# A change to a kernel

A Trainium2 kernel in Tile. Each change is traced through the code before it is run; then its result is given, and at the end why.

## The inputs

The reference program's inputs, by name, type and shape:

~~~text
x: float32 [8, 256, 512]
ctx_2048: float32 [8, 256, 512]
g_xattn: float32 [2]
g_ffn: float32 [2]
L0_xattn_w: float32 [512]
L0_xattn_u: float32 [512]
L0_ffn_W1: float32 [2048, 512]
L0_ffn_W2: float32 [512, 2048]
L0_ffn_W3: float32 [2048, 512]
L1_xattn_time_decay: float32 [512]
L1_xattn_time_first: float32 [512]
L1_ffn_gate_w: float32 [8, 512]
L1_ffn_w1: float32 [8, 1024, 512]
L1_ffn_w2: float32 [8, 512, 1024]
L1_ffn_w3: float32 [8, 1024, 512]
~~~

## The kernel

This version passes the check below.

~~~python
from contextlib import ExitStack
import concourse.bass as bass
import concourse.tile as tile
from concourse import mybir
from concourse._compat import with_exitstack
from concourse.masks import make_identity
FP = mybir.dt.float32
U32 = mybir.dt.uint32
I32 = mybir.dt.int32
AF = mybir.ActivationFunctionType
ALU = mybir.AluOpType
AX = mybir.AxisListType
PSUM = bass.MemoryType.PSUM
DRAM = bass.MemoryType.DRAM
P = 128
T = 256
NS = 8
NT = NS * T
NB = T // P
D = 512
DC = D // P
TG = 512
NG = 4
H0 = 2048
HH = 1024
KC = HH // P
NE = 8
EPS = 1e-5
NEG = -1e38
JITTER2 = 0.02
MOST = 69.0
PARTS = ((0, 256), (256, 384))
CAP = 640
EARLY = (0, 1)
ROW = D + 4
NOBODY = 60000.0
@with_exitstack
def flamingo_kernel(
    ctx: ExitStack,
    tc: tile.TileContext,
    xT: bass.AP,
    ctxT: bass.AP,
    g_xattn: bass.AP,
    g_ffn: bass.AP,
    w0: bass.AP,
    u0: bass.AP,
    W1T: bass.AP,
    W2T: bass.AP,
    W3T: bass.AP,
    td1: bass.AP,
    tf1: bass.AP,
    gateT: bass.AP,
    w1T: bass.AP,
    w2T: bass.AP,
    w3T: bass.AP,
    had: bass.AP,
    out: bass.AP,
):
    nc = tc.nc
    const = ctx.enter_context(tc.tile_pool(name="const", bufs=1))
    wts = ctx.enter_context(tc.tile_pool(name="wts", bufs=2))
    work = ctx.enter_context(tc.tile_pool(name="work", bufs=2))
    small = ctx.enter_context(tc.tile_pool(name="small", bufs=2))
    dram = ctx.enter_context(tc.tile_pool(name="dram", bufs=1, space=DRAM))
    ps_gl = ctx.enter_context(tc.tile_pool(name="ps_gl", bufs=3, space=PSUM))
    ps_o = ctx.enter_context(tc.tile_pool(name="ps_o", bufs=3, space=PSUM))
    ps_st = ctx.enter_context(tc.tile_pool(name="ps_st", bufs=2, space=PSUM))
    def v4(name):
        return work.tile([P, DC, T], FP, tag="v4", name=name, bufs=11)
    def u2(shape, name):
        return work.tile(shape, FP, tag="u2", name=name, bufs=16)
    def h1(width, name):
        return work.tile([P, width], FP, tag="h1", name=name, bufs=18)
    def flat(ap):
        return ap.rearrange("p a t -> p (a t)")
    queue = dram.tile([NE * NT, ROW], FP, name="queue")
    x_in = xT.rearrange("(c p) t -> p c t", p=P)
    ctx_in = ctxT.rearrange("(c p) t -> p c t", p=P)
    x = {}
    def load_x(s):
        x[s] = v4(f"x{s}")
        nc.sync.dma_start(out=x[s], in_=x_in[:, :, s * T : (s + 1) * T])
    def load_ctx(l, s):
        t = v4(f"c{l}_{s}")
        nc.sync.dma_start(out=t, in_=ctx_in[:, :, s * T : (s + 1) * T])
        return t
    def load_w13(src1, src3, name):
        a = wts.tile([P, DC, HH], FP, tag="w1", name=f"w1_{name}")
        b = wts.tile([P, DC, HH], FP, tag="w3", name=f"w3_{name}")
        nc.sync.dma_start(out=a, in_=src1.rearrange("(c p) h -> p c h", p=P))
        nc.sync.dma_start(out=b, in_=src3.rearrange("(c p) h -> p c h", p=P))
        return a, b
    def load_w2(src, name):
        a = wts.tile([P, KC, D], FP, tag="w2", name=f"w2_{name}")
        nc.sync.dma_start(out=a, in_=src.rearrange("(k p) d -> p k d", p=P))
        return a
    def load_const(src, shape, name):
        t = const.tile(shape, FP, tag=name, name=name)
        nc.scalar.dma_start(out=t, in_=src)
        return t
    load_x(0)
    first_ctx = load_ctx(0, 0)
    w2h = [wts.tile([P, KC, D], FP, tag="w2", name=f"w2_{n}") for n in "ab"]
    turned = dram.tile([H0, D], FP, name="turned")
    def by_kj(ap, i):
        return ap.rearrange("(k j i) d -> i k j d", j=8, i=16)[i]
    for i in range(16):
        nc.sync.dma_start(out=w2h[i // KC][:, i % KC, :], in_=by_kj(W2T, i))
    wcol = [load_const(w0, [P, DC], "w0c"), load_const(td1, [P, DC], "w1c")]
    ucol = [load_const(u0, [P, DC], "u0c"), load_const(tf1, [P, DC], "u1c")]
    tgx = load_const(g_xattn.partition_broadcast(P), [P, 2], "tgx")
    tgf = load_const(g_ffn.partition_broadcast(P), [P, 2], "tgf")
    hadm = load_const(had, [P, P], "hadm")
    gate = load_const(gateT, [P, DC, NE], "gate")
    w13 = [load_w13(W1T[:, :HH], W3T[:, :HH], "a")]
    def constant(shape, name, dt=FP):
        return const.tile(shape, dt, tag=name, name=name)
    mean_m = constant([P, P], "mean_m")
    nc.vector.memset(mean_m, 1.0 / D)
    ones = constant([P, P], "ones")
    nc.vector.memset(ones, 1.0)
    mhalf = constant([P, 1], "mhalf")
    nc.vector.memset(mhalf, -0.5)
    ident = constant([P, P], "ident")
    make_identity(nc, ident)
    before = constant([P, P], "before")
    nc.gpsimd.affine_select(
        out=before, in_=ones, compare_op=ALU.is_gt, fill=0.0, base=0,
        pattern=[[1, P]], channel_multiplier=-1,
    )
    rank = constant([P, NE], "rank")
    home = constant([P, NE], "home")
    for e in range(NE):
        nc.vector.memset(rank[:, e : e + 1], float(NE - e))
        nc.vector.memset(home[:, e : e + 1], float(e * NT))
    token_i = constant([P, NT // P], "token_i", I32)
    nc.gpsimd.iota(token_i, pattern=[[P, NT // P]], base=0, channel_multiplier=1)
    token = constant([P, NT // P], "token")
    nc.vector.tensor_copy(token, token_i)
    taken = constant([P, NB, NE], "taken")
    nc.vector.memset(taken, 0.0)
    empty = constant([P, 1, ROW], "empty")
    nc.gpsimd.memset(empty[:, :, :D], 0.0)
    nc.gpsimd.memset(empty[:, :, D:], NOBODY)
    def clear_queues():
        for e in range(NE):
            nc.sync.dma_start(
                out=queue[e * NT : e * NT + CAP, :].rearrange("(b p) d -> p b d", p=P),
                in_=empty.to_broadcast([P, CAP // P, ROW]),
            )
            yield
    had16 = constant([P, P], "had16")
    nc.vector.tensor_tensor(had16, hadm, hadm[:, 112:113].to_broadcast([P, P]), ALU.mult)
    for base, sign in ((0, 1), (15, -1)):
        nc.gpsimd.affine_select(
            out=had16, in_=had16, compare_op=ALU.is_ge, fill=0.0, base=base,
            pattern=[[-16 * sign, 8], [0, 16]], channel_multiplier=sign,
        )
    nc.scalar.activation(tgx, tgx, AF.Tanh)
    nc.scalar.activation(tgf, tgf, AF.Tanh)
    tgf_half = constant([P, 1], "tgf_half")
    nc.vector.tensor_scalar(tgf_half, tgf[:, 1:2], 0.5, None, ALU.mult)
    nc.scalar.activation(wcol[1], wcol[1], AF.Exp)
    nc.vector.tensor_scalar(wcol[1], wcol[1], -1.0, None, ALU.mult)
    decay = constant([P, DC], "decay")
    nc.scalar.activation(decay, wcol[1], AF.Exp)
    less = constant([P, DC], "less")
    nc.vector.tensor_scalar(less, ucol[1], -1.0, 0.0, ALU.mult, ALU.min)
    more_u = constant([P, DC], "more_u")
    nc.vector.tensor_scalar(more_u, ucol[1], 0.0, None, ALU.min)
    nw0 = constant([P, DC], "nw0")
    nc.vector.tensor_scalar(nw0, wcol[0], -1.0, None, ALU.mult)
    def layernorm(src, dst, name):
        s2 = u2([P, 2, T], f"s2_{name}")
        s1 = h1(T, f"s1_{name}")
        nc.vector.tensor_tensor(s2, src[:, 0:2, :], src[:, 2:4, :], ALU.add)
        nc.vector.tensor_tensor(s1, s2[:, 0, :], s2[:, 1, :], ALU.add)
        yield
        mean = ps_st.tile([P, 1, T], FP, tag="st", name=f"mean_{name}")
        nc.tensor.matmul(mean[:, 0, :], lhsT=mean_m, rhs=s1, start=True, stop=True)
        nc.vector.tensor_tensor(dst, src, mean.to_broadcast([P, DC, T]), ALU.subtract)
        yield
        sq = v4(f"sq_{name}")
        nc.scalar.activation(sq, dst, AF.Square)
        q2 = u2([P, 2, T], f"q2_{name}")
        q1 = h1(T, f"q1_{name}")
        nc.vector.tensor_tensor(q2, sq[:, 0:2, :], sq[:, 2:4, :], ALU.add)
        nc.vector.tensor_tensor(q1, q2[:, 0, :], q2[:, 1, :], ALU.add)
        yield
        var = ps_st.tile([P, NB], FP, tag="st", name=f"var_{name}")
        for b in range(NB):
            nc.tensor.matmul(
                var[:, b : b + 1], lhsT=q1[:, b * P : (b + 1) * P], rhs=mean_m[:, 0:1], start=True, stop=True
            )
        rs = small.tile([P, NB], FP, tag="rs", name=f"rs_{name}", bufs=4)
        nc.vector.tensor_scalar(rs, var, EPS, None, ALU.add)
        nc.gpsimd.tensor_tensor(rs, rs, mhalf.to_broadcast([P, NB]), ALU.pow)
        yield
        rstd = ps_st.tile([P, 1, T], FP, tag="st", name=f"rstd_{name}")
        for b in range(NB):
            nc.tensor.transpose(rstd[:, 0, b * P : (b + 1) * P], rs[:, b : b + 1].to_broadcast([P, P]), ident)
        nc.vector.tensor_tensor(dst, dst, rstd.to_broadcast([P, DC, T]), ALU.mult)
        yield
    def wkv(l, s, cx=None):
        if cx is None:
            cx = load_ctx(l, s)
        k = v4(f"k{l}_{s}")
        yield from layernorm(x[s], k, f"k{l}_{s}")
        for hf in range(2):
            cs = slice(2 * hf, 2 * hf + 2)
            one = (decayed_max, bounded)[l]
            yield from one(f"{l}_{s}_{hf}", 2 * hf, k[:, cs, :], cx[:, cs, :], x[s][:, cs, :])
    def attend(l, num, den, xx):
        nc.vector.reciprocal(den, den)
        yield
        nc.vector.tensor_tensor(num, num, den, ALU.mult)
        nc.vector.scalar_tensor_tensor(xx, num, tgx[:, l : l + 1], xx, ALU.mult, ALU.add)
        yield
    def decayed_max(name, c0, kk, vv, xx):
        o, a2, e2, ev, p, q = (u2([P, 2, T + 1], f"{n}_{name}") for n in ("o", "a2", "e2", "ev", "p", "q"))
        dd = u2([P, 2, T], f"dd_{name}")
        nc.vector.memset(o[:, :, 0:1], NEG)
        for t in (a2, e2, ev):
            nc.vector.memset(t[:, :, 0:1], 0.0)
        for j in range(2):
            nc.vector.tensor_tensor_scan(
                o[:, j, 1:], wcol[0][:, c0 + j : c0 + j + 1].to_broadcast([P, T]), kk[:, j, :], NEG, ALU.add, ALU.max
            )
        nc.vector.tensor_tensor(dd, kk, o[:, :, :T], ALU.subtract)
        yield
        for j in range(2):
            c = c0 + j
            nc.scalar.activation(a2[:, j, 1:], dd[:, j, :], AF.Relu, bias=nw0[:, c : c + 1])
            nc.scalar.activation(e2[:, j, 1:], dd[:, j, :], AF.Relu, scale=-1.0, bias=wcol[0][:, c : c + 1])
        nc.scalar.activation(a2[:, :, 1:], a2[:, :, 1:], AF.Exp, scale=-1.0)
        nc.scalar.activation(e2[:, :, 1:], e2[:, :, 1:], AF.Exp, scale=-1.0)
        for j in range(2):
            c = c0 + j
            nc.vector.tensor_scalar(dd[:, j, :], dd[:, j, :], ucol[0][:, c : c + 1], MOST, ALU.add, ALU.min)
        nc.scalar.activation(dd, dd, AF.Exp)
        yield
        nc.vector.tensor_tensor(ev[:, :, 1:], e2[:, :, 1:], vv, ALU.mult)
        nc.vector.tensor_tensor_scan(flat(q), flat(a2), flat(e2), 0.0, ALU.mult, ALU.add)
        nc.vector.tensor_tensor_scan(flat(p), flat(a2), flat(ev), 0.0, ALU.mult, ALU.add)
        yield
        num, den = ev[:, :, :T], e2[:, :, :T]
        nc.vector.tensor_tensor(den, dd, q[:, :, :T], ALU.add)
        nc.vector.tensor_tensor(num, dd, vv, ALU.mult)
        nc.vector.tensor_tensor(num, num, p[:, :, :T], ALU.add)
        yield from attend(0, num, den, xx)
    def bounded(name, c0, kk, vv, xx):
        e1, e2, ev = (u2([P, 2, T], f"{n}_{name}") for n in ("e1", "e2", "ev"))
        p, q = (u2([P, 2, T + 1], f"{n}_{name}") for n in "pq")
        nc.vector.memset(q[:, :, 0:1], 1.0)
        nc.vector.tensor_copy(p[:, :, 0:1], vv[:, :, 0:1])
        for j in range(2):
            c = c0 + j
            nc.scalar.activation(e1[:, j, :], kk[:, j, :], AF.Exp, bias=less[:, c : c + 1])
            nc.scalar.activation(e2[:, j, :], kk[:, j, :], AF.Exp, bias=more_u[:, c : c + 1])
        yield
        nc.vector.tensor_tensor(ev, e1, vv, ALU.mult)
        for new, src in ((q, e1), (p, ev)):
            for j in range(2):
                c = c0 + j
                nc.vector.tensor_tensor_scan(
                    new[:, j, 1:], decay[:, c : c + 1].to_broadcast([P, T]), src[:, j, :], 0.0, ALU.mult, ALU.add
                )
        yield
        nc.vector.tensor_tensor(ev, e2, vv, ALU.mult)
        nc.vector.tensor_tensor(e2, e2, q[:, :, :T], ALU.add)
        nc.vector.tensor_tensor(ev, ev, p[:, :, :T], ALU.add)
        yield from attend(1, ev, e2, xx)
    def transform(mat, i, scale):
        w = w2h[i // KC][:, i % KC, :]
        ps = ps_o.tile([P, D], FP, tag="o", name=f"fw_{i}")
        nc.tensor.matmul(ps, lhsT=mat, rhs=w, start=True, stop=True)
        nc.scalar.activation(w, ps, AF.Copy, scale=scale)
    def fwht_kj():
        for i in range(16):
            transform(hadm, i, 1.0)
            if i % 4 == 3:
                lo = i - 3
                for m in range(lo, i + 1):
                    nc.sync.dma_start(out=by_kj(turned, m), in_=w2h[m // KC][:, m % KC, :])
            yield
    def fwht_i():
        for h in range(2):
            nc.sync.dma_start(
                out=w2h[h], in_=turned[h * HH : (h + 1) * HH, :].rearrange("(k p) d -> p k d", p=P)
            )
        yield
        for k in range(16):
            transform(had16, k, 0.5 / H0 ** 0.5)
            yield
    def dispatch(s):
        for b in range(NB):
            tp = ps_st.tile([P, D], FP, tag="st", name=f"xt_{s}_{b}")
            for c in range(DC):
                nc.tensor.transpose(tp[:, c * P : (c + 1) * P], x[s][:, c, b * P : (b + 1) * P], ident)
            xt = u2([P, D], f"xr_{s}_{b}")
            nc.scalar.copy(xt, tp)
            r0 = (s * NB + b) * P
            nc.sync.dma_start(out=out[r0 : r0 + P, :], in_=xt)
            yield
        m = v4(f"m_{s}")
        yield from layernorm(x[s], m, f"m_{s}")
        lg_ps = ps_st.tile([P, NB, NE], FP, tag="st", name=f"lg_{s}")
        for b in range(NB):
            for c in range(DC):
                nc.tensor.matmul(
                    lg_ps[:, b, :],
                    lhsT=m[:, c, b * P : (b + 1) * P],
                    rhs=gate[:, c, :],
                    start=(c == 0),
                    stop=(c == DC - 1),
                )
        def full(name):
            return small.tile([P, NB, NE], FP, tag=name, name=f"{name}_{s}")
        def col(name):
            return small.tile([P, NB, 1], FP, tag=name, name=f"{name}_{s}")
        def wide(t):
            return t.to_broadcast([P, NB, NE])
        def each(t):
            return t.rearrange("p (o e) -> p o e", o=1).to_broadcast([P, NB, NE])
        lg, ab, fac, df, pos, sel = (full(n) for n in ("lg", "ab", "fac", "df", "pos", "sel"))
        oh = [full("oh0"), full("oh1")]
        mx, sm = col("mx"), col("sm")
        meta = small.tile([P, NB, 4], FP, tag="meta", name=f"meta_{s}")
        nc.vector.tensor_copy(meta[:, :, 0], token[:, s * NB : (s + 1) * NB])
        nc.vector.tensor_copy(lg, lg_ps)
        nc.vector.scalar_tensor_tensor(ab, lg, -1.0, lg, ALU.mult, ALU.max)
        for r in range(2):
            nc.vector.tensor_reduce(mx, lg, AX.X, ALU.max)
            nc.vector.tensor_tensor(pos, lg, wide(mx), ALU.is_equal)
            nc.vector.tensor_tensor(pos, pos, each(rank), ALU.mult)
            nc.vector.tensor_reduce(sm, pos, AX.X, ALU.max)
            if r == 0:
                nc.vector.tensor_copy(meta[:, :, 1:2], sm)
            nc.vector.tensor_tensor(oh[r], each(rank), wide(sm), ALU.is_equal)
            nc.vector.tensor_tensor(fac, ab, wide(mx), ALU.max)
            nc.vector.tensor_tensor(df, wide(mx), lg, ALU.subtract)
            nc.vector.scalar_tensor_tensor(fac, fac, JITTER2, df, ALU.mult, ALU.is_ge)
            nc.scalar.activation(df, df, AF.Exp, scale=-1.0)
            nc.vector.tensor_tensor(df, df, fac, ALU.mult)
            nc.vector.tensor_reduce(sm, df, AX.X, ALU.add)
            nc.vector.reciprocal(sm, sm)
            nc.vector.tensor_scalar(meta[:, :, 2 + r : 3 + r], sm, tgf_half, None, ALU.mult)
            if r == 0:
                nc.vector.scalar_tensor_tensor(lg, oh[0], -1e30, lg, ALU.mult, ALU.add)
            yield
        nc.vector.tensor_tensor(sel, oh[0], oh[1], ALU.add)
        nc.vector.tensor_tensor(taken[:, 1, :], taken[:, 0, :], sel[:, 0, :], ALU.add)
        n_ps = ps_st.tile([P, NB, NE], FP, tag="st", name=f"n_{s}")
        nc.tensor.matmul(n_ps, lhsT=before, rhs=sel, start=True, stop=False)
        nc.tensor.matmul(n_ps, lhsT=ones, rhs=taken, start=False, stop=True)
        nc.vector.tensor_tensor(taken[:, 0, :], taken[:, 1, :], sel[:, 1, :], ALU.add)
        nc.vector.tensor_tensor(pos, n_ps, each(home), ALU.add)
        if s == NS - 1:
            nc.vector.tensor_tensor(pos, pos, each(gap), ALU.add)
        places = []
        for r in range(2):
            nc.vector.tensor_tensor(oh[r], oh[r], pos, ALU.mult)
            nc.vector.tensor_reduce(sm, oh[r], AX.X, ALU.add)
            pl = small.tile([P, NB], U32, tag=f"pl{r}", name=f"pl{r}_{s}")
            nc.vector.tensor_copy(pl, sm[:, :, 0])
            places.append(pl)
        yield
        for b in range(NB):
            tp = ps_st.tile([P, D], FP, tag="st", name=f"mt_{s}_{b}")
            for c in range(DC):
                nc.tensor.transpose(tp[:, c * P : (c + 1) * P], m[:, c, b * P : (b + 1) * P], ident)
            row = u2([P, ROW], f"row_{s}_{b}")
            nc.scalar.copy(row[:, :D], tp)
            nc.gpsimd.tensor_copy(row[:, D:ROW], meta[:, b, :])
            for r in range(2):
                nc.gpsimd.indirect_dma_start(
                    out=queue[:, :],
                    out_offset=bass.IndirectOffsetOnAxis(ap=places[r][:, b : b + 1], axis=0),
                    in_=row,
                    in_offset=None,
                )
            yield
    def hidden(xn, w1, w3, k, width, name):
        cols = slice(k * P, (k + 1) * P)
        if 2 * width <= 512:
            both = ps_gl.tile([P, 2, width], FP, tag="gl", name=f"gl_{name}")
            gp, lp = both[:, 0, :], both[:, 1, :]
        else:
            gp = ps_gl.tile([P, width], FP, tag="gl", name=f"gp_{name}")
            lp = ps_gl.tile([P, width], FP, tag="gl", name=f"lp_{name}")
        for ps, w in ((gp, w1), (lp, w3)):
            for c in range(DC):
                nc.tensor.matmul(ps, lhsT=w[:, c, cols], rhs=xn(c), start=(c == 0), stop=(c == DC - 1))
        t = h1(width, f"t_{name}")
        nc.scalar.activation(t, gp, AF.Tanh, scale=0.5)
        nc.vector.scalar_tensor_tensor(t, t, 1.0, gp, ALU.add, ALU.mult)
        nc.vector.tensor_tensor(t, t, lp, ALU.mult)
        return t
    def run(bg, n):
        for _ in range(n):
            if next(bg, bg) is bg:
                return
    def chain(*gens):
        for gen in gens:
            yield from gen
    def take(gen):
        for _ in gen:
            pass
    xns = {}
    def ffn_norm(s):
        xns[s] = v4(f"xn_{s}")
        yield from layernorm(x[s], xns[s], f"f_{s}")
    def ffn_hidden(s, bg, n):
        hs = []
        for k in range(2 * KC):
            hs.append(hidden(lambda c: xns[s][:, c, :], *w13[k // KC], k % KC, T, f"f{s}_{k}"))
            run(bg, n)
        return hs
    def ffn_out(s, hs, bg, n):
        for c in range(DC):
            o = ps_o.tile([P, T], FP, tag="o", name=f"o_f{s}_{c}")
            for k in range(2 * KC):
                nc.tensor.matmul(
                    o, lhsT=w2h[k // KC][:, k % KC, c * P : (c + 1) * P], rhs=hs[k],
                    start=(k == 0), stop=(k == 2 * KC - 1),
                )
                if k % 4 == 3:
                    run(bg, n)
            nc.vector.scalar_tensor_tensor(
                x[s][:, c, :], o, tgf[:, 0:1], x[s][:, c, :], ALU.mult, ALU.add
            )
    experts = {}
    def load_expert(e):
        a, b = load_w13(w1T[e], w3T[e], f"e{e}")
        experts[e] = (a, b, load_w2(w2T[e], f"e{e}"))
    def unpack(e, mt, n, name):
        who = small.tile([P, n], U32, tag="who", name=f"who_{name}")
        nc.vector.tensor_copy(who, mt[:, :, 0])
        wt, wb = (small.tile([P, n], FP, tag=t, name=f"{t}_{name}") for t in ("wt", "wb"))
        first = float(NE - e)
        nc.vector.scalar_tensor_tensor(wt, mt[:, :, 1], first, mt[:, :, 2], ALU.is_equal, ALU.mult)
        nc.vector.scalar_tensor_tensor(wb, mt[:, :, 1], first, mt[:, :, 3], ALU.not_equal, ALU.mult)
        nc.vector.tensor_tensor(wt, wt, wb, ALU.add)
        return who, wt
    def turn(r, dsts, name):
        tp = ps_st.tile([P, DC, P], FP, tag="st", name=f"rt_{name}")
        for c in range(DC):
            nc.tensor.transpose(tp[:, c, :], r[:, c * P : (c + 1) * P], ident)
        for dst, cs in dsts:
            nc.scalar.copy(dst, tp[:, cs, :])
    parts, metas = {}, {}
    def prepare(e, i):
        lo, width = PARTS[i]
        name = f"{e}_{i}"
        n = width // P
        mt = small.tile([P, n, 4], FP, tag="mt", name=f"mt_{name}")
        r0 = e * NT + lo
        nc.sync.dma_start(out=mt, in_=queue[r0 : r0 + width, D:ROW].rearrange("(b p) d -> p b d", p=P))
        metas[name] = unpack(e, mt, n, f"e{name}")
        per = DC if DC * width <= DC * T else 2
        tiles = [v4(f"q_{name}_{j}") for j in range(DC // per)]
        views = [
            t.rearrange("p c t -> p (c t)")[:, : per * width].rearrange("p (c t) -> p c t", c=per)
            for t in tiles
        ]
        yield
        for b in range(n):
            bs = slice(b * P, (b + 1) * P)
            r = u2([P, D], f"r_{name}_{b}")
            nc.sync.dma_start(out=r, in_=queue[r0 + b * P : r0 + (b + 1) * P, :D])
            turn(r, [(v[:, :, bs], slice(j * per, (j + 1) * per)) for j, v in enumerate(views)], f"{name}_{b}")
            yield
        parts[name] = lambda c: views[c // per][:, c % per, :]
    def old_rows(who, b, end, name):
        g = u2([P, D], f"g_{name}")
        nc.gpsimd.indirect_dma_start(
            out=g, out_offset=None, in_=out[:end, :],
            in_offset=bass.IndirectOffsetOnAxis(ap=who[:, b : b + 1], axis=0),
            bounds_check=end - 1, oob_is_err=False,
        )
        return g
    def new_rows(who, wt, b, g, y, end):
        nc.vector.scalar_tensor_tensor(g, y, wt[:, b : b + 1], g, ALU.mult, ALU.add)
        nc.gpsimd.indirect_dma_start(
            out=out[:end, :],
            out_offset=bass.IndirectOffsetOnAxis(ap=who[:, b : b + 1], axis=0),
            in_=g, in_offset=None, bounds_check=end - 1, oob_is_err=False,
        )
    def expert_part(e, xq, meta, width, name, bg, n, end=NT):
        w1, w3, w2 = experts[e]
        who, wt = meta
        blocks = range(width // P)
        g = [old_rows(who, b, end, f"{name}_{b}") for b in blocks]
        ys = [ps_o.tile([P, D], FP, tag="o", name=f"y_{name}_{b}") for b in blocks]
        pending = []
        def add(k, t):
            for b in blocks:
                i = b * P
                nc.tensor.matmul(
                    ys[b], lhsT=t[:, i : i + P], rhs=w2[:, k, :], start=(k == 0), stop=(k == KC - 1)
                )
        for k in range(KC):
            pending.append((k, hidden(xq, w1, w3, k, width, f"{name}_{k}")))
            if k > 0:
                add(*pending.pop(0))
            run(bg, n)
        add(*pending.pop(0))
        for b in blocks:
            new_rows(who, wt, b, g[b], ys[b], end)
    bg = chain(wkv(0, 0, first_ctx), ffn_norm(0))
    fw = fwht_kj()
    run(bg, 2)
    for _ in fw:
        run(bg, 1)
    fw = fwht_i()
    run(fw, 1)
    load_x(1)
    w13.append(load_w13(W1T[:, HH:], W3T[:, HH:], "b"))
    for _ in bg:
        run(fw, 1)
    take(fw)
    for s in range(NS):
        gens = []
        if s + 1 < NS:
            gens += [wkv(0, s + 1), ffn_norm(s + 1)]
        if s > 0:
            gens += [wkv(1, s - 1), dispatch(s - 1)]
        else:
            gens += [clear_queues()]
        bg = chain(*gens)
        if s + 2 < NS:
            load_x(s + 2)
        hs = ffn_hidden(s, bg, 2)
        if s == NS - 1:
            take(bg)
            n_ps = ps_st.tile([P, NE], FP, tag="st", name="n_early")
            nc.tensor.matmul(n_ps, lhsT=ones, rhs=taken[:, 0, :], start=True, stop=True)
            gap = constant([P, NE], "gap")
            nc.vector.memset(gap, 0.0)
            for e in EARLY:
                nc.vector.tensor_scalar(
                    gap[:, e : e + 1], n_ps[:, e : e + 1], -1.0, float(PARTS[0][1]), ALU.mult, ALU.add
                )
            nc.vector.tensor_scalar(gap, gap, 0.0, None, ALU.max)
            bg = chain(*(prepare(e, 0) for e in EARLY))
            load_expert(EARLY[0])
        ffn_out(s, hs, bg, 2)
        take(bg)
    def part(e, i, bg, n, end=NT):
        name = f"{e}_{i}"
        expert_part(e, parts[name], metas[name], PARTS[i][1], name, bg, n, end)
    bg = chain(wkv(1, NS - 1), dispatch(NS - 1))
    for e in EARLY:
        if e + 1 < NE and e + 1 not in experts:
            load_expert(e + 1)
        part(e, 0, bg, 2, NT - T)
    take(bg)
    n_ps = ps_st.tile([P, NE], FP, tag="st", name="n_all")
    nc.tensor.matmul(n_ps, lhsT=ones, rhs=taken[:, 0, :], start=True, stop=True)
    length = constant([P, NE], "length")
    nc.vector.tensor_tensor(length, n_ps, gap, ALU.add)
    more = constant([1, NE + 1], "more")
    over = constant([1, NE], "over")
    nc.vector.memset(more, 0.0)
    for lo in range(CAP, NT, P):
        nc.vector.tensor_scalar(over, length[0:1, :], float(lo), None, ALU.is_gt)
        nc.vector.tensor_tensor(more[:, :NE], more[:, :NE], over, ALU.add)
    nc.vector.tensor_reduce(more[:, NE:], more[:, :NE], AX.X, ALU.add)
    more_i = constant([1, NE + 1], "more_i", I32)
    nc.vector.tensor_copy(more_i, more)
    todo = [(e, i) for e in range(NE) for i in range(len(PARTS)) if i or e not in EARLY]
    take(prepare(*todo[0]))
    for at, (e, i) in enumerate(todo):
        if e + 1 < NE and e + 1 not in experts:
            load_expert(e + 1)
        bg = prepare(*todo[at + 1]) if at + 1 < len(todo) else iter(())
        part(e, i, bg, 1)
        take(bg)
    at = constant([P, 1], "at")
    def longer(e, n):
        experts[e] = (*load_w13(w1T[e], w3T[e], f"l{e}"), load_w2(w2T[e], f"l{e}"))
        nc.vector.tensor_scalar(at, token[:, 0:1], float(CAP), None, ALU.add)
        with tc.For_i(0, n, 1):
            used, row_f = (small.tile([P, 1], FP, tag=t, name=f"{t}_{e}") for t in ("used", "row_f"))
            row_i = small.tile([P, 1], U32, tag="row_i", name=f"row_i_{e}")
            nc.vector.tensor_scalar(row_f, length[:, e : e + 1], -1.0, None, ALU.add)
            nc.vector.tensor_tensor(used, at, row_f, ALU.is_le)
            nc.vector.tensor_tensor(row_f, at, row_f, ALU.min)
            nc.vector.tensor_scalar(row_f, row_f, float(e * NT), None, ALU.add)
            nc.vector.tensor_copy(row_i, row_f)
            nc.vector.tensor_scalar(at, at, float(P), None, ALU.add)
            r = u2([P, ROW], f"r_l{e}")
            nc.gpsimd.indirect_dma_start(
                out=r, out_offset=None, in_=queue[:, :],
                in_offset=bass.IndirectOffsetOnAxis(ap=row_i[:, 0:1], axis=0),
            )
            mt = small.tile([P, 1, 4], FP, tag="mt", name=f"mt_l{e}")
            nc.vector.tensor_copy(mt[:, 0, :], r[:, D:ROW])
            nc.vector.tensor_scalar(mt[:, 0, 0:1], mt[:, 0, 0:1], -NOBODY, None, ALU.add)
            nc.vector.tensor_tensor(mt[:, 0, 0:1], mt[:, 0, 0:1], used, ALU.mult)
            nc.vector.tensor_scalar(mt[:, 0, 0:1], mt[:, 0, 0:1], NOBODY, None, ALU.add)
            meta = unpack(e, mt, 1, f"l{e}")
            t = v4(f"q_l{e}")
            turn(r, [(t[:, :, :P], slice(0, DC))], f"l{e}")
            expert_part(e, lambda c: t[:, c, :P], meta, P, f"l{e}", iter(()), 0)
    total = nc.values_load(more_i[0:1, NE : NE + 1], min_val=0, max_val=NE * (NT - CAP) // P)
    with tc.If(total > 0):
        for e in range(NE):
            n = nc.values_load(more_i[0:1, e : e + 1], min_val=0, max_val=(NT - CAP) // P)
            with tc.If(n > 0):
                longer(e, n)
def kernel(**inputs):
    import numpy as np
    import concourse.bacc as bacc
    from concourse.bass_utils import run_bass_kernel_spmd
    a = {n: np.asarray(v) for n, v in inputs.items()}
    def cols(v):
        return v.reshape(DC, P).T
    had = np.array([[1.0]], np.float32)
    while had.shape[0] < P:
        had = np.block([[had, had], [had, -had]])
    laid = {
        "xT": a["x"].reshape(-1, D).T,
        "ctxT": a["ctx_2048"].reshape(-1, D).T,
        "g_xattn": a["g_xattn"],
        "g_ffn": a["g_ffn"],
        "w0": cols(a["L0_xattn_w"]),
        "u0": cols(a["L0_xattn_u"]),
        "W1T": a["L0_ffn_W1"].T,
        "W2T": a["L0_ffn_W2"].T,
        "W3T": a["L0_ffn_W3"].T,
        "td1": cols(a["L1_xattn_time_decay"]),
        "tf1": cols(a["L1_xattn_time_first"]),
        "gateT": a["L1_ffn_gate_w"].T.reshape(DC, P, NE).transpose(1, 0, 2),
        "w1T": a["L1_ffn_w1"].transpose(0, 2, 1),
        "w2T": a["L1_ffn_w2"].transpose(0, 2, 1),
        "w3T": a["L1_ffn_w3"].transpose(0, 2, 1),
        "had": had,
    }
    nc = bacc.Bacc("TRN2", target_bir_lowering=False, num_devices=1)
    arrays, args = {}, []
    for name, v in laid.items():
        v = np.ascontiguousarray(v)
        arrays[f"in_{name}"] = v
        args.append(nc.dram_tensor(f"in_{name}", v.shape, mybir.dt.from_np(v.dtype), kind="ExternalInput").ap())
    args.append(nc.dram_tensor("out_0", (NG * TG, D), FP, kind="ExternalOutput").ap())
    with tile.TileContext(nc) as tc:
        flamingo_kernel(tc, *args)
    r = run_bass_kernel_spmd(nc, [arrays], core_ids=[0])
    return r.results[0]["out_0"].reshape(a["x"].shape)
~~~

## The check

Each version is built for the chip and then run in the instruction-level simulator with its race detector on. The run must end, and the outputs must be finite and agree with the reference within bounds. A version can fail by a data race, a semaphore race, a deadlock, NaN or inf, wrong values, a read of memory that it has not written, or a refusal by the build. The simulator fills memory that was never written with NaN and refuses most reads of bytes that still belong to an earlier tile. Tile gives a tile its slot at its first write; tiles of one tag take their slots in the order in which the code first writes them, while other ready work may be reordered; a deadlock over slots is found when the kernel is built. The race detector takes semaphore waits and drains, with what follows from them, as order. Queue order serves between TensorE's matmuls and transposes, except in the row-tile case below; on another engine it does not order a compute instruction's write after an earlier compute instruction's read, whatever the distance. It also counts as data races, when nothing orders them, two engines on one PSUM bank and 32-partition quadrant, reads included; two matmuls from different row tiles of one tiling mode into one bank and quadrant; and two Pool instructions in which different Q7 cores both read or both write the same 16 partitions, the cores being counted from each operand's start partition. A wait on an engine's compute instruction covers its earlier compute instructions. Most reads of SBUF or PSUM bytes last written under another tensor's name are refused, padding included.

## Change 1, to the kernel above

~~~diff
--- before.py
+++ after.py
@@ -31,7 +31,8 @@
 MOST = 69.0
 PARTS = ((0, 256), (256, 384))
 CAP = 640
-EARLY = (0, 1)
+WIDTHS = (0, 256, 320, 384)
+EARLY = (6, 7)
 ROW = D + 4
 NOBODY = 60000.0
 @with_exitstack
@@ -380,22 +381,29 @@
                     in_offset=None,
                 )
             yield
-    def hidden(xn, w1, w3, k, width, name):
-        cols = slice(k * P, (k + 1) * P)
+    def hidden_banks(width, name):
         if 2 * width <= 512:
             both = ps_gl.tile([P, 2, width], FP, tag="gl", name=f"gl_{name}")
-            gp, lp = both[:, 0, :], both[:, 1, :]
-        else:
-            gp = ps_gl.tile([P, width], FP, tag="gl", name=f"gp_{name}")
-            lp = ps_gl.tile([P, width], FP, tag="gl", name=f"lp_{name}")
-        for ps, w in ((gp, w1), (lp, w3)):
+            return both[:, 0, :], both[:, 1, :]
+        return tuple(ps_gl.tile([P, width], FP, tag="gl", name=f"{n}_{name}") for n in ("gp", "lp"))
+    def hidden_products(banks, xn, w1, w3, k, width):
+        cols = slice(k * P, (k + 1) * P)
+        for ps, w in zip(banks, (w1, w3)):
             for c in range(DC):
-                nc.tensor.matmul(ps, lhsT=w[:, c, cols], rhs=xn(c), start=(c == 0), stop=(c == DC - 1))
+                nc.tensor.matmul(
+                    ps[:, :width], lhsT=w[:, c, cols], rhs=xn(c)[:, :width], start=(c == 0), stop=(c == DC - 1)
+                )
+    def gated(banks, width, name):
+        gp, lp = banks
         t = h1(width, f"t_{name}")
         nc.scalar.activation(t, gp, AF.Tanh, scale=0.5)
         nc.vector.scalar_tensor_tensor(t, t, 1.0, gp, ALU.add, ALU.mult)
         nc.vector.tensor_tensor(t, t, lp, ALU.mult)
         return t
+    def hidden(xn, w1, w3, k, width, name):
+        banks = hidden_banks(width, name)
+        hidden_products(banks, xn, w1, w3, k, width)
+        return gated(banks, width, name)
     def run(bg, n):
         for _ in range(n):
             if next(bg, bg) is bg:
@@ -486,25 +494,33 @@
             out_offset=bass.IndirectOffsetOnAxis(ap=who[:, b : b + 1], axis=0),
             in_=g, in_offset=None, bounds_check=end - 1, oob_is_err=False,
         )
-    def expert_part(e, xq, meta, width, name, bg, n, end=NT):
+    def expert_part(e, xq, meta, width, name, bg, n, end=NT, choice=None):
         w1, w3, w2 = experts[e]
         who, wt = meta
         blocks = range(width // P)
         g = [old_rows(who, b, end, f"{name}_{b}") for b in blocks]
         ys = [ps_o.tile([P, D], FP, tag="o", name=f"y_{name}_{b}") for b in blocks]
-        pending = []
-        def add(k, t):
-            for b in blocks:
-                i = b * P
+        def add(k, t, n_blocks):
+            for b in range(n_blocks):
                 nc.tensor.matmul(
-                    ys[b], lhsT=t[:, i : i + P], rhs=w2[:, k, :], start=(k == 0), stop=(k == KC - 1)
+                    ys[b], lhsT=t[:, b * P : (b + 1) * P], rhs=w2[:, k, :], start=(k == 0), stop=(k == KC - 1)
                 )
-        for k in range(KC):
-            pending.append((k, hidden(xq, w1, w3, k, width, f"{name}_{k}")))
-            if k > 0:
-                add(*pending.pop(0))
-            run(bg, n)
-        add(*pending.pop(0))
+        t = None
+        for k in range(KC + 1):
+            banks = hidden_banks(width, f"{name}_{k}") if k < KC else None
+            def products(w):
+                if k < KC and w:
+                    hidden_products(banks, xq, w1, w3, k, w)
+                if k > 0:
+                    add(k - 1, t, -(-w // P))
+            if choice is None:
+                products(width)
+            else:
+                for arm in tc.Switch({mybir.EngineType.PE: choice}, len(WIDTHS)):
+                    products(WIDTHS[arm])
+            if k < KC:
+                t = gated(banks, width, f"{name}_{k}")
+                run(bg, n)
         for b in blocks:
             new_rows(who, wt, b, g[b], ys[b], end)
     bg = chain(wkv(0, 0, first_ctx), ffn_norm(0))
@@ -548,11 +564,16 @@
         take(bg)
     def part(e, i, bg, n, end=NT):
         name = f"{e}_{i}"
-        expert_part(e, parts[name], metas[name], PARTS[i][1], name, bg, n, end)
+        choice = None
+        if i:
+            choice = nc.values_load(
+                choices[0:1, e : e + 1], engines=[mybir.EngineType.PE], min_val=0, max_val=len(WIDTHS) - 1
+            )
+        expert_part(e, parts[name], metas[name], PARTS[i][1], name, bg, n, end, choice)
     bg = chain(wkv(1, NS - 1), dispatch(NS - 1))
     for e in EARLY:
-        if e + 1 < NE and e + 1 not in experts:
-            load_expert(e + 1)
+        if e not in experts:
+            load_expert(e)
         part(e, 0, bg, 2, NT - T)
     take(bg)
     n_ps = ps_st.tile([P, NE], FP, tag="st", name="n_all")
@@ -568,11 +589,19 @@
     nc.vector.tensor_reduce(more[:, NE:], more[:, :NE], AX.X, ALU.add)
     more_i = constant([1, NE + 1], "more_i", I32)
     nc.vector.tensor_copy(more_i, more)
-    todo = [(e, i) for e in range(NE) for i in range(len(PARTS)) if i or e not in EARLY]
+    choice_f = constant([1, NE], "choice_f")
+    nc.vector.memset(choice_f, 0.0)
+    for w in WIDTHS[:-1]:
+        nc.vector.tensor_scalar(over, length[0:1, :], float(PARTS[1][0] + w), None, ALU.is_gt)
+        nc.vector.tensor_tensor(choice_f, choice_f, over, ALU.add)
+    choices = constant([1, NE], "choices", I32)
+    nc.vector.tensor_copy(choices, choice_f)
+    order = [*EARLY, *(e for e in range(NE) if e not in EARLY)]
+    todo = [(e, i) for e in order for i in range(len(PARTS)) if i or e not in EARLY]
     take(prepare(*todo[0]))
     for at, (e, i) in enumerate(todo):
-        if e + 1 < NE and e + 1 not in experts:
-            load_expert(e + 1)
+        if order.index(e) + 1 < NE and order[order.index(e) + 1] not in experts:
+            load_expert(order[order.index(e) + 1])
         bg = prepare(*todo[at + 1]) if at + 1 < len(todo) else iter(())
         part(e, i, bg, 1)
         take(bg)
~~~

### Trace

1. The hunks in order.
- Constants: `WIDTHS = (0, 256, 320, 384)` is new, and `EARLY` goes from (0, 1) to (6, 7).
- `hidden` is split into `hidden_banks` (ps_gl, tag "gl", 3 slots), `hidden_products` (PE writes of `ps[:, :width]`) and `gated` (ScalarE and VectorE reads of the banks, tag "h1").
- `expert_part` runs k from 0 to KC. Products of k and the adds of k-1 form one unit, placed in `tc.Switch` on PE when `choice` is given. It touches "gl" and the "o" tiles `ys`.
- `part` loads a PE register from `choices` when i is 1.
- The early loop loads expert e itself.
- `choice_f` and `choices` are new const tiles; `order` and `todo` put 6 and 7 first.

2. EARLY = (6, 7). At s = 7, `load_expert(EARLY[0])` loads 6. In the early loop 6 is already in `experts`; for 7, `if e not in experts` loads it. Tags w1, w3 and w2 have two slots each: 6 and 7 take them as the dense weights are released after the last `ffn_hidden` and `ffn_out`. The todo list is (6,1), (7,1), (0,0), (0,1), and so on. At (6,1) the next expert is 7, already present. At (7,1) expert 0 is loaded into 6's slots, and 6's last use, (6,1), is earlier in the code. At the last expert, `order.index(e) + 1 < NE` is false. No order of slots is reversed, so this part holds.

3. Is `gap` consistent with the new pair? `for e in EARLY` fills columns 6 and 7, and `prepare(e, 0)` reads rows e*NT to e*NT+255, cleared up to CAP. The home column is e*NT for each expert. The indices follow `EARLY`, so nothing here depends on 0 and 1.

4. Closures. `products` uses `k`, `t` and `banks`, and is called within the same trip. At k = 0 it issues products only. At k = 1 it issues products of 1 and `add(0, t, ...)`, with t from `gated` at k = 0. At k = 8 `banks` is None, the first `if` is skipped, and add(7) is issued with stop true. In the unswitched path with width 256, `-(-256 // 128)` is 2 blocks. `longer` passes width 128, and `xn(c)[:, :128]` is the whole view. The unswitched form gives the same arithmetic as before.

5. Could the switched form deadlock over slots? At width 384, 2*384 = 768 is above 512, so two "gl" tiles are taken per k out of 3 slots. The unit at k = 1 needs the slots of k = 0, released when `gated` of k = 0 has read them. That `gated` does not depend on unit 1, while unit 1 needs t of k = 0 anyway. The three `ys` are first written in unit 1 and fit the three "o" slots once the previous part's `new_rows` is over. No cycle appears.

6. Who writes `choices` before PE loads it? `nc.vector.tensor_copy(choices, choice_f)` does, over all NE columns, before the todo loop. `choice_f` is cleared by memset, and `over` is written before each add. In the early loop i is 0, so `choices` is not touched before it exists. The operand is [1, 1] int32 in SBUF. The body of `tc.Switch` is not printed, so its lowering cannot be judged.

7. Values of the choice. `WIDTHS[:-1]` is (0, 256, 320), and the tests are length > 256, length > 512 and length > 576. So length ≤ 256 gives arm 0 (width 0), 257 to 512 gives arm 1 (256), 513 to 576 gives arm 2 (320), and above 576 gives arm 3 (384). The covered rows suffice for real tokens: 256 + width is at least the length, up to CAP. Rows past the length carry NOBODY and are dropped by `bounds_check`, so finite garbage in them would not reach `out`.

8. Which bytes does an arm leave unwritten? In arm 1, `hidden_products` writes `ps[:, :256]` of [P, 384] tiles. Then, outside the switch, `gated(banks, width, ...)` is called with width 384 and reads whole `gp` and `lp`: `nc.scalar.activation(t, gp, AF.Tanh, scale=0.5)`. Columns 256 to 383 of that tile have no write on this path. The Tanh reads 128 columns × 4 = 512 bytes per partition that no matmul of this tile wrote.

9. Does anything fill them? There is no memset of `gp` or `lp`, and arm 1 does not write the rest. With 3 "gl" slots, these banks were filled earlier by dense tiles `gl_f...` [P, 2, 256], which cover all 512 columns, or by tiles such as `gl_6_0_k`. The bytes are therefore last written under another tensor's name, which the check refuses. PSUM page of the Trainium skill: `first_mm` clears bits over the bank but not data, so the old bytes stay readable as old data; it gives this tile no write there.

10. The same holds for `ys`. In arm 1 `add` covers 2 blocks, yet `for b in blocks: new_rows(...)` reads `ys[2]`, never written on that path. In arm 0 all three `ys` and all `gl` tiles are unwritten. In arm 2 `ys[2]` is written, as ceil(320/128) is 3, but columns 320 to 383 of `gp` are not.

11. Is a partial arm certain to be taken? Each of 2048 tokens goes to two experts: 4096 in all, and `gap` adds at most 256 for each of two experts, 4608 at most. All eight above 576 would need at least 8 × 577 = 4616. So at least one expert has length ≤ 576 on any input and takes arm 0, 1 or 2. With an average of 512 most do, so (6,1) or a part soon after meets it at k = 0.

12. Can Tile's tracking stop this at build time? The arms together include one that writes the full width, so a tile-level access history sees a writer; nothing printed shows a refusal. At run time the skipped write is a fact of the path. The stale data being finite does not help, since the refusal comes at the read.

13. Weighing: the read of unwritten columns of `gp` in `gated`, on the first second-part expert with length ≤ 576, is certain on every schedule and every input. An unseen rule of `tc.Switch` could refuse the build earlier, but no printed line supports that. Wrong values are unlikely, since the garbage rows are dropped. The forecast is a refused read of bytes belonging to an earlier tile.

Verdict before the run: it reads memory that it has not written, or goes out of bounds (chance of passing: 6 in 100).

### Result

The version read memory that it had not written, or went out of bounds.

~~~text
RuntimeError: Attempt to read data for psum tensor gp_6_1_0_5555 (id: 369) accessed memory that's potentially conflicting with
  - gl_7_0_5_5395 (line 386, id: 359)
~~~

## Trying a fix

Steps 8 to 10 found it: `gp_6_1_0` (id 369) is part (6,1) at k = 0, and `gl_7_0_5` (id 359, line 386) is the tile three "gl" slots earlier. Zeroing banks and `ys` before the switch gives every arm written bytes.

~~~diff
--- before.py
+++ after.py
@@ -506,7 +506,13 @@
                     ys[b], lhsT=t[:, b * P : (b + 1) * P], rhs=w2[:, k, :], start=(k == 0), stop=(k == KC - 1)
                 )
+        if choice is not None:
+            for y in ys:
+                nc.vector.memset(y, 0.0)
         t = None
         for k in range(KC + 1):
             banks = hidden_banks(width, f"{name}_{k}") if k < KC else None
+            if choice is not None:
+                for ps in banks or ():
+                    nc.vector.memset(ps, 0.0)
             def products(w):
                 if k < KC and w:
~~~

The memsets write all 384 columns of both banks and all 512 of each `ys` tile, so `gated` and `new_rows` read zeros where an arm skips. Slot counts stay at three and first writes keep their order; matmuls with `start` still overwrite. The risk is arm 0, where no matmul stands between the memset and the Tanh, should the unseen switch lowering carry that order badly. Chance of passing: 74 in 100.

The patched version passed the check.

The run confirms that every second part now reads bytes written under its own names; which arms it took, arm 0 included, is not shown. The patch cures the fault and keeps the switch. It gives up some independence: the matmuls wait for VectorE's zeros, even in arm 3, which overwrites them. The `ys` memsets were not tested alone, and the patched version was not run on a chip.

## Why change 1 failed

The deciding rule is the check's own: most reads of SBUF or PSUM bytes last written under another tensor's name are refused, `gated`'s read of `gp` among them. Before the change, `hidden` wrote `ps` over the full width and `add` covered all `blocks`, so the same reads were safe. On a chip the outputs would likely be unharmed: each column is one row, the skipped rows carry `NOBODY`, and `bounds_check=end - 1` drops them. Not run.

The trace in hindsight. The forecast before the run was right, and steps 8 and 9 decided it. Step 11's bound holds: 4096 + 512 = 4608 against 8 × 577 = 4616, so a narrow arm is certain; its "most do" is a guess that the bound does not need. The runs settle two doubts: the build accepted the switch (steps 6 and 12), and no slot deadlock arose (step 5). One detail of step 5 is wrong: k = 0 holds two of the three "gl" slots, so k = 1 needs only one of them besides the third slot; its conclusion stands. The unwritten `ys[2]` of step 10 would be met only after the first refused read, in arm 0 or 1, so no message showed it. The patched version zeroes `ys` as well.

To carry over. When the extent of a write becomes a runtime choice, compare the bytes that each arm writes with those that the code after the switch reads, and check that the remainder has been written under the same tile's name before it is read.
